# A change to a kernel

A Trainium2 kernel in raw Bass. Each change is traced through the code before it is run; then its result is given, and at the end why.

## The inputs

From the reference program:

~~~python
kernel_name = 'mk_gps_d1_gnn_r8_a39a78'
~~~

The reference program's inputs, by name, type and shape:

~~~text
x: float32 [6250, 256]
src: int32 [100000]
dst: int32 [100000]
L0_gnn_W: float32 [256, 256]
L0_gnn_conv_bias: float32 [256]
L0_gnn_ln_weight: float32 [256]
L0_gnn_ln_bias: float32 [256]
L0_gnn_prelu_a: float32 [1]
L0_mix_t: float32 [4]
L0_mix_w_qkv: float32 [256, 384]
L0_mix_mem_kv: float32 [2, 4, 32, 4]
L0_mix_w_out: float32 [128, 256]
L0_mix_b_out: float32 [256]
L0_mix_g_out: float32 [256]
L0_mix_g_pre: float32 [256]
L0_ffn_gamma: float32 [256]
L0_ffn_beta: float32 [256]
L0_ffn_Wr: float32 [256, 8]
L0_ffn_br: float32 [8]
L0_ffn_W1: float32 [8, 256, 512]
L0_ffn_b1: float32 [8, 512]
L0_ffn_W2: float32 [8, 512, 256]
L0_ffn_b2: float32 [8, 256]
~~~

## The kernel

This version passes the check below. Parts that the changes do not touch are left out, as marked.

~~~python
import concourse.bass as bass
from concourse import mybir
from contextlib import ExitStack
f32, i32, bf16, f16 = mybir.dt.float32, mybir.dt.int32, mybir.dt.bfloat16, mybir.dt.float16
i16 = mybir.dt.int16
ALU, ACT, AX = mybir.AluOpType, mybir.ActivationFunctionType, mybir.AxisListType
P = 128
N, E, D = 6250, 100000, 256
NX, HID, EPS = 8, 512, 1e-5
HEADS, DH, MEM = 4, 32, 4
KC = D // P
HC = HID // P
T = -(-N // P)
TAIL = N - (T - 1) * P
NP = T * P
GC = 4
GE = GC * P
NG = -(-E // GE)
GH = NG // 2
# ... lines 20 to 28 stand in the diff
DWB = (5, 5, 6, 7, 8, 8, 8, 9)
DW = max(DWB)
# ... lines 31 to 35 left out
GQ = NG - ND
FIRST = (1 - GQ) % 4
ZR = 6
WC = 2
NWC = -(-T // WC)
ACCW = N + P
assert ACCW >= (N // WIN + 1) * WIN and ND < GH and NG == 2 * GH and NG == 4 * T and NC % (2 * OHC) == 0 and T % 4 == 1
PADNODE = 8191
SW = -(-N // WIN)
NTILE = (2 * N + NX * (P - 1)) // P
NSTEP = NTILE + 1
assert (NTILE - 1) % 4 == 0
# ... lines 48 to 54 stand in the diff
PIECE = 250
NPIECE = N // PIECE
SPAN = 2 * PIECE
NSPAN = -(-N // SPAN)
assert NPIECE * PIECE == N
SLAB = 4 * P
NSLAB = -(-T // 4)
NPAIR = -(-T // 2)
def build(nc, a_x, a_src, a_dst, a_gw, a_cb, a_lnw, a_lnb, a_pre, a_wqkv, a_mk, a_mv, a_wout, a_bout,
          a_gout, a_gpre, a_gamma, a_beta, a_wr, a_br, a_w1, a_w2, a_b2, a_out):
    table = nc.dram_tensor("table", (N, D), f32, kind="Internal").ap()
    outside = nc.dram_tensor("outside", (P, NC), f32, kind="Internal").ap()
    ntable = nc.dram_tensor("ntable", (N, D + 2), f32, kind="Internal").ap()
    dflat = nc.dram_tensor("dflat", (NP,), f32, kind="Internal").ap()
    with ExitStack() as ctx:
        def sb(name, shape, dt=f32):
            return ctx.enter_context(nc.sbuf_tensor(name, shape, dt))
        def semaphore(phase, name):
            phase.append(nc.alloc_semaphore(name))
            return phase[-1]
# ... lines 75 to 77 left out
        R1 = sb("R1", [P, T * D])
        R2 = sb("R2", [P, KC * NP])
        R3 = sb("R3", [P, KC * ACCW])
        RG = sb("RG", [P, 4 * W1ROW])
        x_all = R1[:, 0:T * D].rearrange("p (t f) -> p t f", f=D)
        zT = R2[:, :].rearrange("p (k n) -> p k n", k=KC)
# ... lines 84 to 93 left out
        acc = R3[:, :].rearrange("p (k n) -> p k n", k=KC)
        grows = RG[:, 0:16 * D].rearrange("p (s f) -> p s f", f=D)
        dstrel = sb("dstrel", [P, NG + 1, GC])
# ... lines 97 to 102 left out
        srci = sb("srci", [P, NG, GC], i32)
        base_i = sb("base_i", [1, NG], i32)
        off_i = sb("off_i", [1, GC, GH], i32)
        first_i = sb("first_i", [1, GH], i32)
# ... lines 107 to 110 left out
        zrow = sb("zrow", [P, ZR, D])
        vsl = sb("vsl", [P, 2, P + 1])
        flag_i = sb("flag_i", [1, 1], i32)
        ident = sb("ident", [P, P])
        ones = sb("ones", [P, P])
# ... lines 116 to 122 stand in the diff
        beta = sb("beta", [P, KC])
        wr = sb("wr", [P, KC, NX])
# ... lines 125 to 133 left out
        deg = sb("deg", [P, T])
        dinv = sb("dinv", [P, T])
        rstd = sb("rstd", [P, T])
        zs_s = sb("zs_s", [P, T])
        zs_b = sb("zs_b", [P, T])
        cq = sb("cq", [P, T])
        x1s = sb("x1s", [P, T])
        x1b = sb("x1b", [P, T])
        ssq = sb("ssq", [P, T])
        sa = sb("sa", [P, T])
        sc = sb("sc", [P, T])
        sd = sb("sd", [P, T])
        slot = sb("slot", [P, 4, D])
# ... lines 147 to 154 left out
        ps = [ctx.enter_context(nc.psum_tensor(f"ps{i}", [P, 512], f32)) for i in range(8)]
        def window(k):
            return ps[k][:, 0:KC * WIN].rearrange("p (h w) -> p h w", h=KC)
        class Chain:
            def __init__(self, eng, s, start=0):
                self.eng, self.s, self.n = eng, s, start
            def done(self, ins):
# ... lines 162 to 188 stand in the diff
        least, cut, bad = (sb(name, [P, GC]) for name in ("least", "cut", "bad"))
        inblk = S_t[:, :, :, :].rearrange("p s c w -> p (s c w)")[:, 500:500 + P]
        isd = sb("isd", [P, 2])
        iokey_i = S_t[:, :, :, :].rearrange("p s c w -> p (s c w)").bitcast(i32)[:, 0:T * DW]
# ... lines 193 to 241 stand in the diff
                    (gpre[:, :], a_gpre.rearrange("(p k) -> p k", k=KC)),
                    (gamma[:, :], a_gamma.rearrange("(p k) -> p k", k=KC)),
# ... lines 244 to 247 left out
                    (gout[:, :], a_gout.unsqueeze(0).to_broadcast([P, D])),
                    (pre[:, :], a_pre.unsqueeze(0).to_broadcast([P, 1])),
                    (brr[:, :], a_br.unsqueeze(0).to_broadcast([P, NX])),
# ... lines 251 to 281 stand in the diff
                    if t >= UN:
                        act.wait_ge(sum_ok, t - UN + 1)
                    act.activation(slot[:, t % UN, :], x_all[:, t, :], ACT.Copy,
                                   accum_out=total_x[:, t:t + 1]).then_inc(sum_ok, 1)
                def squares(t, u):
                    act.wait_ge(sum_ok, t + (T + 2 - UN))
                    act.activation(slot[:, u, :], x_all[:, bass.ds(t, 1), :].rearrange("p a f -> p (a f)"),
                                   ACT.Square, bias=negmean[:, bass.ds(t, 1)],
                                   accum_out=ssq[:, bass.ds(t, 1)]).then_inc(sum_ok, 1)
                for t in range(T):
                    sums(t)
                act.wait_ge(sum_ok, T)
                act.activation(negmean, total_x, ACT.Copy, scale=-1.0 / D).then_inc(sum_ok, 1)
                act.wait_ge(sum_ok, T + 1)
                with nc.scalar.Fori(0, U) as i:
# ... lines 297 to 325 stand in the diff
                def step(ins):
                    nonlocal n
# ... lines 328 to 459 stand in the diff
                ch.done(nc.vector.tensor_tensor(bad[h, :], bad[h, :], cut[h, :], ALU.add))
                ch.done(nc.vector.scalar_tensor_tensor(cut[h, :], bad[h, :], -1e5, least[h, :], ALU.mult, ALU.add))
# ... lines 462 to 488 stand in the diff
                ch.done(nc.vector.tensor_scalar(slowT[:, ND:NG, :], dstrel[:, ND:NG, :], float(WIN), -1e6, ALU.is_lt,
                                                ALU.mult))
                ch.done(nc.vector.tensor_tensor(slowT, slowT, dT, ALU.add))
# ... lines 492 to 550 stand in the diff
        mrow = slotb[:, 0, 0:P]
# ... lines 552 to 591 left out
        def block_rows(b):
# ... lines 593 to 601 stand in the diff
            key_ok = semaphore(phase, "a_chunk_onehots")
# ... lines 603 to 613 left out
            v_ok = semaphore(phase, "a_values_copied")
# ... lines 615 to 634 left out
            xb_ok = semaphore(phase, "a_x_plus_norm")
# ... lines 636 to 645 left out
            def _(sp):
# ... lines 647 to 659 left out
                for q in range(-2, GQ - 2):
# ... lines 661 to 664 left out
                    if q == B1 + 6:
                        sp.wait_ge(dr_ok, 1)
                        sp.dma_start(dflat.rearrange("(t p) -> t p", p=P), ksl[0:T, 0, :]).then_inc(dr_out, 16)
                sp.wait_ge(dr_out, 16)
                sp.wait_ge(blk_t, NDB - 1)
                sp.dma_start(dall, dflat[0:N].unsqueeze(0).to_broadcast([P, N])).then_inc(da_in, 16)
                sp.wait_ge(pe_done, GQ - 2)
                sp.dma_start(gw, a_gw.rearrange("(k p) n -> p k n", p=P)).then_inc(late, 16)
                for dest, source in ((cbf, a_cb), (lnwf, a_lnw), (lnbf, a_lnb)):
                    sp.dma_start(dest[:, :], source.rearrange("(k p) -> p k", p=P),
                                 allow_slow_non_contiguous=True).then_inc(late, 16)
                sp.wait_ge(late, 16 * 4)
# ... lines 677 to 683 stand in the diff
                        s = 4 * ((q + FIRST) % 4) + c
                        nc.gpsimd.indirect_dma_start(
                            out=grows[:, s, :], out_offset=None, in_=table,
                            in_offset=bass.IndirectOffsetOnAxis(ap=srci[:, ND + q, c:c + 1], axis=0),
                        ).then_inc(got[s], 16)
# ... lines 689 to 752 left out
                def flip(t):
                    pe.wait_ge(q_n, t + 1)
                    if t >= 1:
                        pe.wait_ge(qt_ok, t)
                    nc.tensor.transpose(psT, ksl[:, t % 2, :], ident[:, :]).then_inc(qt_ps, 1)
# ... lines 758 to 885 left out
                def onehots(q):
                    if q >= 2:
                        v.wait_ge(pe_done, q - 1)
                    nc.vector.tensor_tensor(
                        S_t[:, q % 2, :, :], dstrel[:, ND + q, :].unsqueeze(2).to_broadcast([P, GC, WIN]),
                        iwin[:, 0:WIN].unsqueeze(1).to_broadcast([P, GC, WIN]), ALU.is_equal).then_inc(s_ok, 1)
# ... lines 892 to 1097 left out
        phase = []
# ... lines 1099 to 1208 left out
        NR = 4
# ... lines 1210 to 1226 left out
        phase = []
        with nc.Block(no_gpsimd_drain=True) as block:
# ... lines 1229 to 1237 left out
            af_ok = semaphore(phase, "r_affine_slab")
# ... lines 1239 to 1247 left out
            n_ok = semaphore(phase, "r_n_ready")
            keep = [semaphore(phase, f"r_n_kept{k}") for k in range(NR)]
# ... lines 1250 to 1255 left out
            pl = semaphore(phase, "r_pool_order")
# ... lines 1257 to 1261 left out
            inv_ok = semaphore(phase, "r_inverse_psum")
# ... lines 1263 to 1266 left out
            nw_ok = semaphore(phase, "r_row_weights_joined")
            psW = [ps[0], ps[1]]
# ... lines 1269 to 1276 stand in the diff
                def store_x1(h):
                    lo, hi = 4 * h, min(4 * h + 4, T)
                    sp.wait_ge(x_ok, -(-hi // 2))
                    if hi < T:
                        sp.dma_start(a_out[lo * P:hi * P, :].rearrange("(t p) f -> p t f", p=P),
                                     o_all[:, lo:hi, :]).then_inc(x1_out[h // W1H], 16)
                    else:
                        sp.dma_start(a_out[lo * P:N, :], o_all[0:TAIL, lo, :]).then_inc(x1_out[h // W1H], 16)
# ... lines 1285 to 1360 left out
                def flip(p):
                    pe.wait_ge(x_ok, p + 1)
                    if p >= 2:
                        pe.wait_ge(f_ok, p - 1)
                    for u, t in enumerate(pair(p)):
                        for k in range(KC):
                            last = nc.tensor.transpose(psF[p % 2][:, (KC * u + k) * P:(KC * u + k + 1) * P],
                                                       o_all[:, t, k * P:(k + 1) * P], ident[:, :])
                    last.then_inc(f_ps, 1)
# ... lines 1370 to 1677 left out
        phase = expert_phase
        with nc.Block(no_gpsimd_drain=True) as block:
            x_in = [semaphore(phase, f"e_x{k}") for k in range(4)]
# ... lines 1681 to 1709 left out
                def flip(t, s, turn):
                    pe.wait_ge(x_in[s], turn * 16 + 16)
                    pe.wait_ge(u_ok, t + 1)
                    for k in range(KC):
                        last = nc.tensor.transpose(psX[s % 2][:, k * P:(k + 1) * P], xr[:, s, k * P:(k + 1) * P],
                                                   ident[:, :])
                    last.then_inc(xt_ps, 1)
# ... lines 1717 to 1872 left out
~~~

## The check

Each version is built for the chip and then run in the instruction-level simulator with its race detector on. The run must end, and the outputs must be finite and agree with the reference within bounds. A version can fail by a data race, a semaphore race, a deadlock, NaN or inf, wrong values, a read of memory that it has not written, or a refusal by the build. The simulator fills memory that was never written with NaN and refuses most reads of bytes that still belong to an earlier tile.

## Change 1, to the kernel above

~~~diff
--- before.py
+++ after.py
@@ -20,9 +20,11 @@
 WIN = 96
 NC = NG * GC
 OHC = 14
-OHB = NC // OHC
+AHC = 28
+OHB = NC // AHC
 OHR = 4
-assert OHB % OHR == 0
+ECOL = E // P
+assert OHB % OHR == 0 and ECOL < NC and E - ECOL * P <= P
 DBLK = ((0, 27), (27, 38), (38, 46), (46, 53), (53, 59), (59, 65), (65, 70), (70, 75))
 ND = DBLK[-1][1]
 NDB = len(DBLK)
@@ -48,7 +50,6 @@
 IB = 7
 NB = 7
 assert 2 * T == 2 * NB * IB
-ZS = 16
 UN = 4
 U = T // UN
 W1ROW = KC * HID + HC
@@ -116,7 +117,6 @@
         tri = sb("tri", [P, P])
         iwin = sb("iwin", [P, P])
         valid = sb("valid", [P, 1])
-        negbig = sb("negbig", [P, 1])
         wqkv = sb("wqkv", [P, KC, 384])
         gpre = sb("gpre", [P, KC])
         gamma = sb("gamma", [P, KC])
@@ -162,27 +162,28 @@
                 self.n = self.n + 1
                 ins.then_inc(self.s, 1)
                 self.eng.wait_ge(self.s, self.n)
-        dst_ld = R3[:, 0:1024].bitcast(i32).rearrange("p (h e) -> p h e", h=2)
-        src_ld = R3[:, 1024:2048].bitcast(i32).rearrange("p (h e) -> p h e", h=2)
-        dstf = R3[:, 2048:3072].rearrange("p (h e) -> p h e", h=2)
-        relf = R3[:, 3072:4096].rearrange("p (h e) -> p h e", h=2)
-        srcf = R3[:, 4096:5120].rearrange("p (h e) -> p h e", h=2)
-        tmpf = R3[:, 5120:6144].rearrange("p (h e) -> p h e", h=2)
-        dT = R3[:, 6144:6144 + NC].rearrange("p (g c) -> p g c", c=GC)
-        dTi = R3[:, 7000:7000 + NC].bitcast(i32)
-        hiI = R3[:, 7800:7800 + NC].bitcast(i32)
-        loI = R3[:, 8600:8600 + NC].bitcast(i32)
-        hiB = R3[:, 9400:9400 + NC // 2].bitcast(bf16)
-        loB = R3[:, 9800:9800 + NC // 2].bitcast(bf16)
-        iox = RG[:, 0:P * OHC // 2].bitcast(bf16).rearrange("p (j c) -> p j c", c=OHC)
-        ohlo = [R2[:, 1250 * k:1250 * k + P * OHC // 2].bitcast(bf16).rearrange("p (j c) -> p j c", c=OHC)
+        zflat = zrow[:, :, :].rearrange("p s f -> p (s f)")
+        sflat = slot[:, :, :].rearrange("p s f -> p (s f)")
+        dst_ld = zflat[:, 0:1024].bitcast(i32).rearrange("p (h e) -> p h e", h=2)
+        dstf = zflat[:, 0:1024].rearrange("p (h e) -> p h e", h=2)
+        src_ld = R3[:, 0:1024].bitcast(i32).rearrange("p (h e) -> p h e", h=2)
+        srcf = R3[:, 0:1024].rearrange("p (h e) -> p h e", h=2)
+        ends = R3[:, 1024:1024 + NC].bitcast(i32)
+        hiI = R3[:, 2000:2000 + NC].bitcast(i32)
+        loI = R3[:, 3000:3000 + NC].bitcast(i32)
+        hiB = R3[:, 4000:4000 + NC // 2].bitcast(bf16)
+        loB = R3[:, 4500:4500 + NC // 2].bitcast(bf16)
+        relf = RG[:, 0:1024].rearrange("p (h e) -> p h e", h=2)
+        tmpf = sflat[:, 0:1024].rearrange("p (h e) -> p h e", h=2)
+        dT = RG[:, 2048:2048 + NC].rearrange("p (g c) -> p g c", c=GC)
+        slowT = RG[:, 2848:2848 + NC].rearrange("p (g c) -> p g c", c=GC)
+        iox = RG[:, 0:P * AHC // 2].bitcast(bf16).rearrange("p (j c) -> p j c", c=AHC)
+        ohlo = [R2[:, 2500 * k:2500 * k + P * AHC // 2].bitcast(bf16).rearrange("p (j c) -> p j c", c=AHC)
                 for k in range(OHR)]
-        ohhi = [R2[:, 1250 * k + 900:1250 * k + 900 + T * OHC // 2].bitcast(bf16).rearrange("p (j c) -> p j c", c=OHC)
+        ohhi = [R2[:, 2500 * k + 1800:2500 * k + 1800 + T * AHC // 2].bitcast(bf16).rearrange("p (j c) -> p j c", c=AHC)
                 for k in range(OHR)]
-        slowT = R3[:, 10200:10200 + NC].rearrange("p (g c) -> p g c", c=GC)
         zeroB = slotb[:, 0, 0:P // 2].bitcast(bf16)
-        zslot = RG[:, 0:ZS * D].rearrange("p (s f) -> p s f", s=ZS)
-        root3, val3, tmp3 = (RG[:, 3560 + 3 * T * k:3560 + 3 * T * (k + 1)] for k in range(3))
+        root3, val3, tmp3 = (RG[:, 3660 + 3 * T * k:3660 + 3 * T * (k + 1)] for k in range(3))
         negmean, total_x = sd[:, :], sa[:, :]
         iwin_i = slotb[:, 1, 0:P].bitcast(i32)
         cols = sb("cols", [P, 16])
@@ -193,49 +194,81 @@
         FULL = GH * GE
         TWICE = 2 * FULL - E
         assert 0 <= TWICE < GE
+        ZD, ZA = 3, 2
+        ZG = ZD + ZA
+        NZG = -(-(T - 1) // ZG)
+        def dve_tiles(g):
+            return [t for t in range(g * ZG, min(g * ZG + ZG, T)) if t % ZG < ZD]
+        def act_tiles(g):
+            return [t for t in range(g * ZG, min(g * ZG + ZG, T)) if t % ZG >= ZD]
+        def made(tiles, t):
+            return sum(len(tiles(g)) for g in range(t // ZG)) + len([u for u in tiles(t // ZG) if u <= t])
+        def pair(p):
+            return range(2 * p, min(2 * p + 2, T))
+        EARLY = 2
+        POOLED = 6
+        later = []
+        got = [semaphore(later, f"a_rows{k}") for k in range(16)]
         phase = []
         with nc.Block(no_gpsimd_drain=True) as block:
             pads = semaphore(phase, "p_pads")
+            w_end = semaphore(phase, "p_edge_ends_in")
             d_in = semaphore(phase, "p_dst_in")
             e_in = semaphore(phase, "p_src_in")
-            st_sum = semaphore(phase, "p_variance")
-            st_inv = semaphore(phase, "p_stat_inverse")
-            st_ok = semaphore(phase, "p_stats_ready")
             x_in = [semaphore(phase, f"p_x_in{k}") for k in range(7)]
             w_in = semaphore(phase, "p_weights_in")
-            const = semaphore(phase, "p_const")
+            iw_ok = semaphore(phase, "p_iota")
+            id_ok = semaphore(phase, "p_identity")
+            blk_in = semaphore(phase, "p_block_masks")
+            twice = semaphore(phase, "p_doubles_padded")
             dv = semaphore(phase, "p_dve_order")
             pl = semaphore(phase, "p_pool_order")
-            rel_ok = semaphore(phase, "p_rel_ready")
+            iox_ok = semaphore(phase, "p_wide_iota")
+            hi_ok = semaphore(phase, "p_tile_numbers")
+            hb_ok = semaphore(phase, "p_tile_numbers_short")
+            cast_ok = semaphore(phase, "p_edges_cast")
             tr_ok = semaphore(phase, "p_transposed")
             tr_ev = semaphore(phase, "p_transposed_copied")
-            bt_ok = semaphore(phase, "p_base_transposed")
+            rt_ok = semaphore(phase, "p_offsets_transposed")
+            rel_ev = semaphore(phase, "p_offsets_copied")
             least_ok = semaphore(phase, "p_chunk_least")
             first_ok = semaphore(phase, "p_block_first")
+            rel_ok = semaphore(phase, "p_offsets_ready")
+            col_ok = semaphore(phase, "p_bases_ready")
+            bt_ok = semaphore(phase, "p_base_transposed")
             oh_ok = semaphore(phase, "p_onehots_ready")
             oh_free = semaphore(phase, "p_onehots_free")
             deg_ok = semaphore(phase, "p_deg_ready")
             slow_ok = semaphore(phase, "p_outside_ready")
             slow_out = semaphore(phase, "p_outside_stored")
-            root_in = semaphore(phase, "p_root_in")
-            root_ok = semaphore(phase, "p_root_done")
+            sum_ok = semaphore(phase, "p_sums")
+            p_in = semaphore(phase, "p_product_in")
+            p_root = semaphore(phase, "p_product_root")
             aff_ok = semaphore(phase, "p_affine_ready")
-            z_ok = semaphore(phase, "p_z_ready")
-            sum_ok = semaphore(phase, "p_sums")
-            iox_ok = semaphore(phase, "p_wide_iota")
+            val_ok = semaphore(phase, "p_values_ready")
+            root_ok = semaphore(phase, "p_roots_ready")
+            inv_ok = semaphore(phase, "p_inverse_roots")
+            zd_ok = semaphore(phase, "p_z_by_vector")
+            za_ok = semaphore(phase, "p_z_by_scalar")
+            tw = semaphore(phase, "p_table_written")
             zt_ps = semaphore(phase, "p_zT_psum")
             zt_ok = semaphore(phase, "p_zT_copied")
-            tw = [semaphore(phase, f"p_table{k}") for k in range(4)]
+            own_p = semaphore(phase, "p_own_rows_by_pool")
             @block.sync
             def _(sp):
+                sp.dma_start(ends[:, 0:ECOL], a_dst[0:P * ECOL].rearrange("(p e) -> p e", e=ECOL)).then_inc(w_end, 16)
                 for src_, dst_, sem_ in ((a_dst, dst_ld, d_in), (a_src, src_ld, e_in)):
                     for h, at in enumerate((0, E - FULL)):
                         sp.dma_start(dst_[0:GH, h, :], src_[at:at + FULL].rearrange("(p e) -> p e", e=GE)).then_inc(sem_, 16)
-                sp.wait_ge(pads, 1)
+                    if sem_ is d_in:
+                        sp.wait_ge(pads, 1)
+                        sp.dma_start(ends[0:E - P * ECOL, ECOL:ECOL + 1],
+                                     a_dst[P * ECOL:E].rearrange("(p e) -> p e", e=1)).then_inc(w_end, 16)
                 for k in range(7):
                     lo, hi = 7 * k, min(7 * k + 7, T - 1)
                     sp.dma_start(x_all[:, lo:hi, :],
                                  a_x[lo * P:hi * P, :].rearrange("(t p) f -> p t f", p=P)).then_inc(x_in[k], 16)
+                sp.wait_ge(pads, 2)
                 sp.dma_start(x_all[0:TAIL, T - 1, :], a_x[(T - 1) * P:N, :]).then_inc(x_in[6], 16)
                 for d_, s_ in (
                     (wqkv[:, :, :], a_wqkv.rearrange("(k p) n -> p k n", p=P)),
@@ -251,31 +284,39 @@
                     (mk[:, :], a_mk), (mvv[:, :], a_mv),
                 ):
                     sp.dma_start(d_, s_).then_inc(w_in, 16)
+                for g in range(NZG):
+                    lo, hi = g * ZG, min(g * ZG + ZG, T - 1)
+                    sp.wait_ge(zd_ok, made(dve_tiles, hi - 1))
+                    sp.wait_ge(za_ok, made(act_tiles, hi - 1))
+                    sp.dma_start(table[lo * P:hi * P, :].rearrange("(t p) f -> p t f", p=P),
+                                 x_all[:, lo:hi, :]).then_inc(tw, 16)
+                sp.wait_ge(zd_ok, made(dve_tiles, T - 1))
+                sp.wait_ge(za_ok, made(act_tiles, T - 1))
+                sp.dma_start(table[(T - 1) * P:N, :], x_all[0:TAIL, T - 1, :]).then_inc(tw, 16)
                 sp.wait_ge(slow_ok, 1)
                 sp.dma_start(outside, slowT.rearrange("p g c -> p (g c)")).then_inc(slow_out, 16)
-                def write(q, h):
-                    sp.wait_ge(z_ok, q * 4 + 4)
-                    sp.dma_start(table[bass.ds(q * (4 * P), 4 * P), :].rearrange("(t p) f -> p t f", p=P),
-                                 zslot[:, 4 * h:4 * h + 4, :]).then_inc(tw[h], 16)
-                with nc.sync.Fori(0, T // ZS) as i:
-                    for h in range(4):
-                        write(i * 4 + h, h)
-                sp.wait_ge(z_ok, T)
-                sp.dma_start(table[(T - 1) * P:N, :], zslot[0:TAIL, 0, :]).then_inc(tw[0], 16)
-                for h in range(4):
-                    sp.wait_ge(tw[h], 16 * (T // ZS + (1 if h == 0 else 0)))
+                sp.wait_ge(slow_out, 16)
+                sp.wait_ge(tw, 16 * (NZG + 1))
+                sp.wait_ge(w_in, 16 * 12)
             @block.scalar
             def _(act):
-                for n, dest in enumerate((dT, dstrel, srci)):
+                act.wait_ge(iw_ok, 1)
+                act.activation(iox[:, :, :], iwin[:, :].unsqueeze(2).to_broadcast([P, P, AHC]),
+                               ACT.Copy).then_inc(iox_ok, 1)
+                act.wait_ge(hi_ok, 1)
+                act.activation(hiB, hiI, ACT.Copy).then_inc(hb_ok, 1)
+                h = slice(0, GH)
+                act.wait_ge(e_in, 16 * 2)
+                act.activation(srcf[h, :, :], src_ld[h, :, :], ACT.Copy).then_inc(cast_ok, 1)
+                act.wait_ge(twice, 1)
+                act.activation(dstf[h, :, :], dst_ld[h, :, :], ACT.Copy).then_inc(cast_ok, 1)
+                def turned_out(dest, bank, h):
+                    return act.activation(dest[:, h * GH:(h + 1) * GH, :].rearrange("p g c -> p c g"),
+                                          ps[bank][:, 0:GC * GH].rearrange("p (c g) -> p c g", c=GC), ACT.Copy)
+                for n, dest in enumerate((srci, dT)):
                     for h in range(2):
                         act.wait_ge(tr_ok, 2 * n + h + 1)
-                        act.activation(dest[:, h * GH:(h + 1) * GH, :].rearrange("p g c -> p c g"),
-                                       ps[2 * n + h][:, 0:GC * GH].rearrange("p (c g) -> p c g", c=GC),
-                                       ACT.Copy).then_inc(tr_ev, 1)
-                    if n == 0:
-                        act.wait_ge(const, 3)
-                        act.activation(iox[:, :, :], iwin[:, :].unsqueeze(2).to_broadcast([P, P, OHC]),
-                                       ACT.Copy).then_inc(iox_ok, 1)
+                        turned_out(dest, 2 * n + h, h).then_inc(tr_ev, 1)
                 def sums(t):
                     if t % 7 == 0 and t // 7 < 7:
                         act.wait_ge(x_in[t // 7], 16 * (2 if t // 7 == 6 else 1))
@@ -297,29 +338,27 @@
                     for u in range(UN):
                         squares(i * UN + u, u)
                 squares(T - 1, 0)
-                act.wait_ge(root_in, 1)
-                act.activation(root3[:, 0:2 * T], val3[:, 0:2 * T], ACT.Sqrt).then_inc(root_ok, 1)
-                act.wait_ge(root_in, 2)
-                act.activation(root3[:, 2 * T:3 * T], deg[:, :], ACT.Sqrt).then_inc(root_ok, 1)
+                act.wait_ge(p_in, 1)
+                act.activation(zs_s[:, :], zs_b[:, :], ACT.Sqrt).then_inc(p_root, 1)
                 act.wait_ge(aff_ok, 1)
-                def z_tiles(q, h, turn):
-                    if not (isinstance(turn, int) and turn == 0):
-                        act.wait_ge(tw[h], turn * 16)
-                        act.wait_ge(zt_ps, q * 4 - 12)
-                    for u in range(4):
-                        act.activation(zslot[:, 4 * h + u, :],
-                                       x_all[:, bass.ds(q * 4 + u, 1), :].rearrange("p a f -> p (a f)"),
-                                       ACT.Identity, bias=zs_b[:, bass.ds(q * 4 + u, 1)],
-                                       scale=zs_s[:, bass.ds(q * 4 + u, 1)]).then_inc(z_ok, 1)
-                for h in range(4):
-                    z_tiles(h, h, 0)
-                with nc.scalar.Fori(1, T // ZS) as i:
-                    for h in range(4):
-                        z_tiles(i * 4 + h, h, i)
-                act.wait_ge(tw[0], T // ZS * 16)
-                act.wait_ge(zt_ps, T - ZS)
-                act.activation(zslot[:, 0, :], x_all[:, T - 1, :], ACT.Identity, bias=zs_b[:, T - 1:T],
-                               scale=zs_s[:, T - 1:T]).then_inc(z_ok, 1)
+                for g in range(NZG):
+                    for t in act_tiles(g):
+                        act.activation(x_all[:, t, :], x_all[:, t, :], ACT.Identity, bias=zs_b[:, t:t + 1],
+                                       scale=zs_s[:, t:t + 1]).then_inc(za_ok, 1)
+                act.wait_ge(val_ok, 1)
+                act.activation(root3, val3, ACT.Sqrt).then_inc(root_ok, 1)
+                def turned_z(p):
+                    n = len(pair(p)) * P
+                    act.wait_ge(zt_ps, p + 1)
+                    act.activation(zT[:, :, 2 * p * P:2 * p * P + n],
+                                   ps[p % 4][:, 0:KC * n].rearrange("p (k n) -> p k n", k=KC), ACT.Copy).then_inc(zt_ok, 1)
+                for p in range(NPAIR // 2):
+                    turned_z(p)
+                for h in range(2):
+                    act.wait_ge(rt_ok, h + 1)
+                    turned_out(dstrel, 4 + h, h).then_inc(rel_ev, 1)
+                for p in range(NPAIR // 2, NPAIR):
+                    turned_z(p)
             @block.gpsimd
             def _(pool):
                 n = 0
@@ -328,132 +367,180 @@
                     n += 1
                     ins.then_inc(pl, 1)
                     pool.wait_ge(pl, n)
+                step(nc.gpsimd.iota(iwin_i, pattern=[[1, P]], base=0, channel_multiplier=0))
+                step(nc.gpsimd.tensor_copy(iwin[:, :], iwin_i))
+                pool.sem_inc(iw_ok, 1)
                 step(nc.gpsimd.memset(ident[:, :], 0.0))
                 step(nc.gpsimd.affine_select(out=ident[:, :], in_=ident[:, :], compare_op=ALU.not_equal, fill=1.0,
                                              base=0, pattern=[[-1, P]], channel_multiplier=1))
-                pool.sem_inc(const, 1)
+                pool.sem_inc(id_ok, 1)
+                pool.wait_ge(d_in, 16 * 2)
+                nc.gpsimd.memset(dst_ld[0:1, 1, 0:TWICE], PADNODE).then_inc(twice, 1)
                 step(nc.gpsimd.memset(ones[:, :], 1.0))
                 step(nc.gpsimd.memset(inblk, 0.0))
                 for a, b in DBLK:
                     step(nc.gpsimd.tensor_copy(inblk[:, a:b], ident[:, a:a + 1].to_broadcast([P, b - a])))
                 step(nc.gpsimd.affine_select(out=isd[:, 0:1], in_=ones[:, 0:1], compare_op=ALU.is_gt, fill=0.0,
                                              base=ND, pattern=[[0, 1]], channel_multiplier=-1))
-                pool.sem_inc(const, 1)
                 step(nc.gpsimd.memset(isd[:, 1:2], 1.0))
                 for _, g1, d in reversed(RUNS):
                     step(nc.gpsimd.affine_select(out=isd[:, 1:2], in_=isd[:, 1:2], compare_op=ALU.is_ge,
                                                  fill=float(-(-WIN // d)), base=-g1, pattern=[[0, 1]], channel_multiplier=1))
-                step(nc.gpsimd.iota(iwin_i, pattern=[[1, P]], base=0, channel_multiplier=0))
-                step(nc.gpsimd.tensor_copy(iwin[:, :], iwin_i))
-                pool.sem_inc(const, 1)
+                pool.sem_inc(blk_in, 1)
                 step(nc.gpsimd.affine_select(out=tri[:, :], in_=ones[:, :], compare_op=ALU.is_gt, fill=0.0,
                                              base=0, pattern=[[1, P]], channel_multiplier=-1))
                 step(nc.gpsimd.affine_select(out=valid[:, :], in_=ones[:, 0:1], compare_op=ALU.is_gt, fill=0.0,
                                              base=TAIL, pattern=[[0, 1]], channel_multiplier=-1))
                 step(nc.gpsimd.iota(iokey_i, pattern=[[1, T * DW]], base=0, channel_multiplier=0))
                 step(nc.gpsimd.tensor_copy(iokey[:, :], iokey_i))
-                pool.sem_inc(const, 1)
-                var, two = sc[:, :], slice(0, 2 * T)
-                pool.wait_ge(sum_ok, 2 * T + 1)
-                step(nc.gpsimd.tensor_scalar(var, ssq[:, :], 1.0 / D, None, ALU.mult))
-                step(nc.gpsimd.tensor_scalar(val3[:, 0:T], var, EPS, None, ALU.add))
-                pool.sem_inc(st_sum, 1)
-                pool.wait_ge(st_inv, 1)
-                step(nc.gpsimd.tensor_tensor(val3[:, T:2 * T], val3[:, T:2 * T], var, ALU.mult))
-                step(nc.gpsimd.tensor_scalar(val3[:, T:2 * T], val3[:, T:2 * T], float(D), 1e-24, ALU.mult, ALU.max))
-                pool.sem_inc(root_in, 1)
                 pool.wait_ge(w_in, 16 * 12)
                 for k in range(KC):
                     step(nc.gpsimd.tensor_scalar(wqkv[:, k, :], wqkv[:, k, :], gpre[:, k:k + 1], None, ALU.mult))
-                step(nc.gpsimd.tensor_scalar(negbig[:, :], valid[:, :], 1e30, -1e30, ALU.mult, ALU.add))
-                pool.wait_ge(st_inv, 2)
-                step(nc.gpsimd.tensor_tensor(tmp3[:, two], root3[:, two], root3[:, two], ALU.mult))
-                step(nc.gpsimd.tensor_tensor(tmp3[:, two], tmp3[:, two], val3[:, two], ALU.mult))
-                step(nc.gpsimd.tensor_scalar(tmp3[:, two], tmp3[:, two], -0.5, 1.5, ALU.mult, ALU.add))
+                pool.wait_ge(inv_ok, 1)
+                step(nc.gpsimd.tensor_tensor(tmp3, root3, root3, ALU.mult))
+                step(nc.gpsimd.tensor_tensor(tmp3, tmp3, val3, ALU.mult))
+                step(nc.gpsimd.tensor_scalar(tmp3, tmp3, -0.5, 1.5, ALU.mult, ALU.add))
                 step(nc.gpsimd.tensor_tensor(rstd[:, :], root3[:, 0:T], tmp3[:, 0:T], ALU.mult))
+                step(nc.gpsimd.tensor_tensor(cq[:, :], root3[:, T:2 * T], tmp3[:, T:2 * T], ALU.mult))
+                step(nc.gpsimd.tensor_tensor(dinv[:, :], root3[:, 2 * T:3 * T], tmp3[:, 2 * T:3 * T], ALU.mult))
                 step(nc.gpsimd.tensor_tensor(x1b[:, :], negmean, rstd[:, :], ALU.mult))
-                step(nc.gpsimd.tensor_tensor(cq[:, :], root3[:, T:2 * T], tmp3[:, T:2 * T], ALU.mult))
-                pool.sem_inc(st_ok, 1)
                 step(nc.gpsimd.tensor_scalar(x1s[:, :], rstd[:, :], 1.0, None, ALU.add))
+                step(nc.gpsimd.tensor_tensor(sc[:, :], deg[:, :], dinv[:, :], ALU.mult))
                 step(nc.gpsimd.tensor_scalar(cq[:, :], cq[:, :], float(D) ** 0.5, None, ALU.mult))
-                pool.wait_ge(aff_ok, 1)
-                step(nc.gpsimd.tensor_tensor(sc[:, :], deg[:, :], dinv[:, :], ALU.mult))
                 step(nc.gpsimd.tensor_tensor(cq[:, :], cq[:, :], sc[:, :], ALU.mult))
-                pool.wait_ge(slow_out, 16)
-                nc.gpsimd.memset(acc[:, :, N:ACCW], 0.0).then_inc(pl, 1)
-                def own_rows(t):
-                    pool.wait_ge(zt_ok, t + 5)
-                    nc.gpsimd.tensor_copy(acc[:, :, bass.ds(t * P, P)], zT[:, :, bass.ds(t * P, P)]).then_inc(pl, 1)
-                with nc.gpsimd.Fori(0, U) as i:
-                    for u in range(0, UN, 2):
-                        own_rows(i * UN + u)
-                pool.wait_ge(zt_ok, T + 4)
-                nc.gpsimd.tensor_copy(acc[:, :, (T - 1) * P:N], zT[:, :, (T - 1) * P:N]).then_inc(pl, 1)
-                pool.wait_ge(pl, n + 2 + U * UN // 2)
+                step(nc.gpsimd.memset(acc[:, :, N:ACCW], 0.0))
+                for p in range(POOLED):
+                    pool.wait_ge(zt_ok, p + 1)
+                    nc.gpsimd.tensor_copy(acc[:, :, 2 * p * P:(2 * p + 2) * P],
+                                          zT[:, :, 2 * p * P:(2 * p + 2) * P]).then_inc(own_p, 1)
+                pool.wait_ge(tw, 16 * (NZG + 1))
+                pool.wait_ge(tr_ev, 2)
+                pool.wait_ge(rt_ok, 2)
+                pool.wait_ge(col_ok, 1)
+                for q in range(EARLY):
+                    for c in range(GC):
+                        s = 4 * ((q + FIRST) % 4) + c
+                        nc.gpsimd.indirect_dma_start(
+                            out=grows[:, s, :], out_offset=None, in_=table,
+                            in_offset=bass.IndirectOffsetOnAxis(ap=srci[:, ND + q, c:c + 1], axis=0),
+                        ).then_inc(got[s], 16)
+                pool.wait_ge(own_p, POOLED)
             @block.tensor
             def _(pe):
                 pe.sem_inc(oh_free, OHR)
-                pe.sem_inc(zt_ok, 4)
-                pe.wait_ge(const, 1)
-                for n, arr in enumerate((dstf, relf, srcf)):
-                    if n == 1:
-                        pe.wait_ge(const, 2)
-                        pe.wait_ge(least_ok, 1)
-                        nc.tensor.matmul(ps[6][0:GH, 500:501], inblk[0:GH, 0:GH], least[0:GH, 0:1], start=True,
-                                         stop=True).then_inc(first_ok, 1)
-                    pe.wait_ge(rel_ok, n + 1)
+                pe.wait_ge(id_ok, 1)
+                for n, arr in enumerate((srcf, dstf)):
+                    pe.wait_ge(cast_ok, n + 1)
                     for h in range(2):
                         for c in range(GC):
                             last = nc.tensor.transpose(ps[2 * n + h][:, c * GH:(c + 1) * GH],
                                                        arr[0:GH, h, c * P:(c + 1) * P], ident[0:GH, 0:GH])
                         last.then_inc(tr_ok, 1)
-                pe.wait_ge(rel_ok, 4)
-                for k in range(4):
-                    nc.tensor.transpose(ps[6][0:1, k * GH:(k + 1) * GH], cols[0:GH, k:k + 1], ident[0:GH, 0:GH])
-                pe.wait_ge(tr_ev, 1)
-                for k in range(GC + 1):
-                    last = nc.tensor.transpose(ps[0][0:1, k * GH:(k + 1) * GH], cols[0:GH, 4 + k:5 + k],
-                                               ident[0:GH, 0:GH])
-                last.then_inc(bt_ok, 1)
                 pe.wait_ge(oh_ok, 1)
                 nc.tensor.matmul(ps[7][:, 0:T], zeroB, zeroB[:, 0:T], start=True, stop=False)
                 with nc.tensor.Fori(0, OHB // OHR) as i:
                     for k in range(OHR):
                         pe.wait_ge(oh_ok, i * OHR + (k + 2))
-                        for c in range(OHC):
+                        for c in range(AHC):
                             last = nc.tensor.matmul(ps[7][:, 0:T], ohlo[k][:, :, c], ohhi[k][:, :, c],
                                                     start=False, stop=False)
                         last.then_inc(oh_free, 1)
                 nc.tensor.matmul(ps[7][:, 0:T], zeroB, zeroB[:, 0:T], start=False, stop=True).then_inc(deg_ok, 1)
-                def flip(t, u):
-                    pe.wait_ge(z_ok, t + 1)
-                    pe.wait_ge(zt_ok, t + 1)
-                    for k in range(KC):
-                        last = nc.tensor.transpose(ps[u % 4][:, k * P:(k + 1) * P], zslot[:, u, k * P:(k + 1) * P],
-                                                   ident[:, :])
+                def flip(p):
+                    pe.wait_ge(zd_ok, made(dve_tiles, pair(p)[-1]))
+                    pe.wait_ge(za_ok, made(act_tiles, pair(p)[-1]))
+                    if p >= 4:
+                        pe.wait_ge(zt_ok, p - 3)
+                    n = len(pair(p)) * P
+                    for u, t in enumerate(pair(p)):
+                        for k in range(KC):
+                            last = nc.tensor.transpose(ps[p % 4][:, k * n + u * P:k * n + (u + 1) * P],
+                                                       x_all[:, t, k * P:(k + 1) * P], ident[:, :])
                     last.then_inc(zt_ps, 1)
-                with nc.tensor.Fori(0, T // ZS) as i:
-                    for u in range(ZS):
-                        flip(i * ZS + u, u)
-                flip(T - 1, 0)
+                pe.wait_ge(tr_ev, 4)
+                for p in range(8):
+                    flip(p)
+                pe.wait_ge(blk_in, 1)
+                pe.wait_ge(least_ok, 1)
+                nc.tensor.matmul(ps[6][0:GH, 500:501], inblk[0:GH, 0:GH], least[0:GH, 0:1], start=True,
+                                 stop=True).then_inc(first_ok, 1)
+                for p in range(8, 12):
+                    flip(p)
+                pe.wait_ge(rel_ok, 1)
+                for h in range(2):
+                    for c in range(GC):
+                        last = nc.tensor.transpose(ps[4 + h][:, c * GH:(c + 1) * GH], relf[0:GH, h, c * P:(c + 1) * P],
+                                                   ident[0:GH, 0:GH])
+                    last.then_inc(rt_ok, 1)
+                for p in range(12, 18):
+                    flip(p)
+                pe.wait_ge(col_ok, 1)
+                for k in range(4):
+                    nc.tensor.transpose(ps[6][0:1, k * GH:(k + 1) * GH], cols[0:GH, k:k + 1], ident[0:GH, 0:GH])
+                for k in range(GC + 1):
+                    last = nc.tensor.transpose(ps[7][0:1, k * GH:(k + 1) * GH], cols[0:GH, 4 + k:5 + k],
+                                               ident[0:GH, 0:GH])
+                last.then_inc(bt_ok, 1)
+                for p in range(18, NPAIR):
+                    flip(p)
             @block.vector
             def _(v):
+                nc.vector.memset(ends[:, ECOL:NC], PADNODE).then_inc(pads, 1)
                 nc.vector.memset(x_all[:, T - 1, :], 0.0).then_inc(pads, 1)
                 nc.vector.memset(dstrel[:, NG, :], -1.0)
                 nc.vector.memset(zeroB, 0.0).then_inc(oh_ok, 1)
                 ch = Chain(v, dv)
-                v.wait_ge(d_in, 16 * 2)
                 h = slice(0, GH)
-                ch.done(nc.vector.memset(dst_ld[0:1, 1, 0:TWICE], PADNODE))
-                ch.done(nc.vector.tensor_copy(dstf[h, :, :], dst_ld[h, :, :]))
-                v.sem_inc(rel_ok, 1)
-                ch.done(nc.vector.tensor_reduce(cols[h, 0:2], dstf[h, :, :], AX.X, ALU.min))
+                v.wait_ge(w_end, 16 * 2)
+                ch.done(nc.vector.tensor_scalar(hiI, ends, 7, None, ALU.arith_shift_right))
+                v.sem_inc(hi_ok, 1)
+                ch.done(nc.vector.tensor_scalar(loI, ends, P - 1, None, ALU.bitwise_and))
+                ch.done(nc.vector.tensor_copy(loB, loI))
+                v.wait_ge(hb_ok, 1)
+                v.wait_ge(iox_ok, 1)
+                def onehots(m, k):
+                    v.wait_ge(oh_free, m + 1)
+                    lo = loB[:, bass.ds(m * AHC, AHC)].unsqueeze(1)
+                    hi = hiB[:, bass.ds(m * AHC, AHC)].unsqueeze(1)
+                    nc.vector.tensor_tensor(ohlo[k], lo.to_broadcast([P, P, AHC]), iox, ALU.is_equal)
+                    nc.vector.tensor_tensor(ohhi[k], hi.to_broadcast([P, T, AHC]), iox[:, 0:T, :],
+                                            ALU.is_equal).then_inc(oh_ok, 1)
+                with nc.vector.Fori(0, OHB // OHR) as i:
+                    for k in range(OHR):
+                        onehots(i * OHR + k, k)
+                v.wait_ge(sum_ok, 2 * T + 1)
+                ve, norm = val3[:, 0:T], val3[:, T:2 * T]
+                nc.vector.tensor_scalar(sc[:, :], ssq[:, :], 1.0 / D, None, ALU.mult)
+                ch.done(nc.vector.tensor_scalar(ve, ssq[:, :], 1.0 / D, EPS, ALU.mult, ALU.add))
+                ch.done(nc.vector.reciprocal(norm, ve))
+                ch.done(nc.vector.tensor_tensor(norm, norm, sc[:, :], ALU.mult))
+                ch.done(nc.vector.tensor_scalar(norm, norm, float(D), 1e-24, ALU.mult, ALU.max))
+                v.wait_ge(cast_ok, 2)
                 ch.done(nc.vector.tensor_reduce(least[h, :], dstf[h, 0, :].rearrange("p (c e) -> p c e", c=GC), AX.X,
                                                 ALU.min))
                 v.sem_inc(least_ok, 1)
-                ch.done(nc.vector.tensor_scalar(relf[h, 1, :], dstf[h, 1, :], cols[h, 1:2], None, ALU.subtract))
+                v.wait_ge(deg_ok, 1)
+                prod, inv, fix = zs_b[:, :], zs_s[:, :], sc[:, :]
+                ch.done(nc.vector.scalar_tensor_tensor(prod, ps[7][:, 0:T], 1.0, ve, ALU.add, ALU.mult))
+                v.sem_inc(p_in, 1)
+                nc.vector.tensor_scalar(deg[:, :], ps[7][:, 0:T], 1.0, None, ALU.add)
+                ch.done(nc.vector.tensor_scalar(val3[:, 2 * T:3 * T], ps[7][:, 0:T], 1.0, None, ALU.add))
+                v.sem_inc(val_ok, 1)
+                v.wait_ge(p_root, 1)
+                ch.done(nc.vector.reciprocal(inv, inv))
+                ch.done(nc.vector.tensor_tensor(fix, inv, inv, ALU.mult))
+                ch.done(nc.vector.tensor_tensor(fix, fix, prod, ALU.mult))
+                ch.done(nc.vector.tensor_scalar(fix, fix, -0.5, 1.5, ALU.mult, ALU.add))
+                ch.done(nc.vector.tensor_tensor(inv, inv, fix, ALU.mult))
+                ch.done(nc.vector.tensor_tensor(zs_b[:, :], negmean, zs_s[:, :], ALU.mult))
+                v.sem_inc(aff_ok, 1)
+                for g in range(NZG):
+                    for t in dve_tiles(g):
+                        nc.vector.tensor_scalar(x_all[:, t, :], x_all[:, t, :], zs_s[:, t:t + 1], zs_b[:, t:t + 1],
+                                                ALU.mult, ALU.add).then_inc(zd_ok, 1)
                 v.wait_ge(first_ok, 1)
                 ch.done(nc.vector.tensor_copy(cols[h, 8:9], ps[6][0:GH, 500:501]))
+                ch.done(nc.vector.tensor_reduce(cols[h, 0:2], dstf[h, :, :], AX.X, ALU.min))
                 ch.done(nc.vector.tensor_scalar(cols[h, 4:8], least[h, :], cols[h, 8:9], None, ALU.subtract))
                 ch.done(nc.vector.tensor_scalar(bad[h, :], cols[h, 4:8], 0.0, None, ALU.is_lt))
                 ch.done(nc.vector.tensor_scalar(cut[h, :], cols[h, 4:8], float(DLIM), None, ALU.is_gt))
@@ -462,27 +549,21 @@
                 ch.done(nc.vector.tensor_scalar(cut[h, :], cut[h, :], cols[h, 0:1], isd[h, 0:1], ALU.subtract,
                                                 ALU.mult))
                 ch.done(nc.vector.tensor_scalar(cut[h, :], cut[h, :], cols[h, 0:1], None, ALU.add))
+                nc.vector.tensor_scalar(relf[h, 1, :], dstf[h, 1, :], cols[h, 1:2], None, ALU.subtract)
                 for c in range(GC):
                     last = nc.vector.tensor_scalar(relf[h, 0, c * P:(c + 1) * P], dstf[h, 0, c * P:(c + 1) * P],
                                                    cut[h, c:c + 1], None, ALU.subtract)
                 ch.done(last)
                 v.sem_inc(rel_ok, 1)
-                v.wait_ge(e_in, 16 * 2)
-                ch.done(nc.vector.tensor_copy(srcf[h, :, :], src_ld[h, :, :]))
-                v.sem_inc(rel_ok, 1)
+                v.wait_ge(root_ok, 1)
+                ch.done(nc.vector.reciprocal(root3, root3))
+                v.sem_inc(inv_ok, 1)
                 ch.done(nc.vector.tensor_scalar(tmpf[h, :, :], dstf[h, :, :], float(N), None, ALU.is_lt))
                 ch.done(nc.vector.tensor_tensor(tmpf[h, :, :], tmpf[h, :, :], relf[h, :, :], ALU.mult))
                 ch.done(nc.vector.tensor_reduce(cols[h, 2:4], tmpf[h, :, :], AX.X, ALU.max))
-                v.wait_ge(const, 3)
                 ch.done(nc.vector.tensor_tensor(cols[h, 2:3], cols[h, 2:3], isd[h, 1:2], ALU.mult))
-                v.sem_inc(rel_ok, 1)
-                v.wait_ge(tr_ev, 2)
-                dflat = dT.rearrange("p g c -> p (g c)")
-                ch.done(nc.vector.tensor_copy(dTi, dflat))
-                ch.done(nc.vector.tensor_scalar(hiI, dTi, 7, None, ALU.arith_shift_right))
-                ch.done(nc.vector.tensor_scalar(loI, dTi, P - 1, None, ALU.bitwise_and))
-                ch.done(nc.vector.tensor_copy(hiB, hiI))
-                ch.done(nc.vector.tensor_copy(loB, loI))
+                v.sem_inc(col_ok, 1)
+                v.wait_ge(rel_ev, 2)
                 v.wait_ge(tr_ev, 4)
                 for g0, g1, d in RUNS:
                     nc.vector.tensor_scalar(slowT[:, g0:g1, :], dstrel[:, g0:g1, :], float(d), -1e6, ALU.is_lt, ALU.mult)
@@ -492,59 +573,15 @@
                 v.sem_inc(slow_ok, 1)
                 v.wait_ge(bt_ok, 1)
                 ch.done(nc.vector.tensor_copy(base_i[0:1, :], ps[6][0:1, 0:NG]))
-                ch.done(nc.vector.tensor_scalar(off_i[0:1, :, :].rearrange("p c g -> p (c g)"), ps[0][0:1, 0:GC * GH], 0.0,
+                ch.done(nc.vector.tensor_scalar(off_i[0:1, :, :].rearrange("p c g -> p (c g)"), ps[7][0:1, 0:GC * GH], 0.0,
                                                 float(DLIM), ALU.max, ALU.min))
-                ch.done(nc.vector.tensor_copy(first_i[0:1, :], ps[0][0:1, GC * GH:(GC + 1) * GH]))
+                ch.done(nc.vector.tensor_copy(first_i[0:1, :], ps[7][0:1, GC * GH:(GC + 1) * GH]))
                 ch.done(nc.vector.tensor_reduce(small[0:1, 0:1], ps[6][0:1, NG:2 * NG], AX.X, ALU.max))
                 ch.done(nc.vector.tensor_scalar(flag_i[0:1, :], small[0:1, 0:1], float(WIN), None, ALU.is_ge))
-                v.wait_ge(iox_ok, 1)
-                def onehots(m, k):
-                    v.wait_ge(oh_free, m + 1)
-                    lo = loB[:, bass.ds(m * OHC, OHC)].unsqueeze(1)
-                    hi = hiB[:, bass.ds(m * OHC, OHC)].unsqueeze(1)
-                    nc.vector.tensor_tensor(ohlo[k], lo.to_broadcast([P, P, OHC]), iox, ALU.is_equal)
-                    nc.vector.tensor_tensor(ohhi[k], hi.to_broadcast([P, T, OHC]), iox[:, 0:T, :],
-                                            ALU.is_equal).then_inc(oh_ok, 1)
-                with nc.vector.Fori(0, OHB // OHR - 2) as i:
-                    for k in range(OHR):
-                        onehots(i * OHR + k, k)
-                v.wait_ge(st_sum, 1)
-                ch.done(nc.vector.reciprocal(val3[:, T:2 * T], val3[:, 0:T]))
-                v.sem_inc(st_inv, 1)
-                for k in range(OHR):
-                    onehots(OHB - 2 * OHR + k, k)
-                v.wait_ge(root_ok, 1)
-                ch.done(nc.vector.reciprocal(root3[:, 0:2 * T], root3[:, 0:2 * T]))
-                v.sem_inc(st_inv, 1)
-                for k in range(OHR):
-                    onehots(OHB - OHR + k, k)
-                v.wait_ge(deg_ok, 1)
-                inv, fix = root3[:, 2 * T:3 * T], tmp3[:, 2 * T:3 * T]
-                ch.done(nc.vector.tensor_scalar(deg[:, :], ps[7][:, 0:T], 1.0, None, ALU.add))
-                v.sem_inc(root_in, 1)
-                v.wait_ge(root_ok, 2)
-                ch.done(nc.vector.reciprocal(inv, inv))
-                ch.done(nc.vector.tensor_tensor(fix, inv, inv, ALU.mult))
-                ch.done(nc.vector.tensor_tensor(fix, fix, deg[:, :], ALU.mult))
-                ch.done(nc.vector.tensor_scalar(fix, fix, -0.5, 1.5, ALU.mult, ALU.add))
-                ch.done(nc.vector.tensor_tensor(dinv[:, :], inv, fix, ALU.mult))
-                v.wait_ge(st_ok, 1)
-                ch.done(nc.vector.tensor_tensor(zs_s[:, :], rstd[:, :], dinv[:, :], ALU.mult))
-                ch.done(nc.vector.tensor_tensor(zs_b[:, :], x1b[:, :], dinv[:, :], ALU.mult))
-                v.sem_inc(aff_ok, 1)
-                v.wait_ge(slow_out, 16)
-                def keep(t, u):
-                    v.wait_ge(zt_ps, t + 1)
-                    nc.vector.tensor_copy(zT[:, :, bass.ds(t * P, P)],
-                                          ps[u][:, 0:D].rearrange("p (k n) -> p k n", k=KC)).then_inc(zt_ok, 1)
-                with nc.vector.Fori(0, U) as i:
-                    for u in range(UN):
-                        if u % 2 == 1:
-                            v.wait_ge(zt_ps, i * UN + (u + 1))
-                            nc.vector.tensor_copy(acc[:, :, bass.ds((i * UN + u) * P, P)],
-                                                  ps[u][:, 0:D].rearrange("p (k n) -> p k n", k=KC))
-                        keep(i * UN + u, u)
-                keep(T - 1, 0)
+                for p in range(POOLED, NPAIR):
+                    lo, hi = 2 * p * P, min((2 * p + 2) * P, N)
+                    v.wait_ge(zt_ok, p + 1)
+                    nc.vector.tensor_copy(acc[:, :, lo:hi], zT[:, :, lo:hi])
         over(phase)
         rs = cq
         negM = small[:, 1:2]
@@ -593,9 +630,8 @@
             return adj[b % 2][:, T - KC:T, :]
         def block_of(m):
             return next(b for b, (g0, g1) in enumerate(DBLK) if m < g1 * GC)
-        phase = []
+        phase = later
         with nc.Block(no_gpsimd_drain=True) as block:
-            got = [semaphore(phase, f"a_rows{k}") for k in range(16)]
             pe_done = semaphore(phase, "a_group_multiplied")
             s_ok = semaphore(phase, "a_onehots")
             acc_ok = semaphore(phase, "a_group_added")
@@ -677,7 +713,7 @@
                 sp.wait_ge(da_in, 16)
             @block.gpsimd
             def _(pool):
-                for q in range(GQ):
+                for q in range(EARLY, GQ):
                     if q >= 4:
                         pool.wait_ge(pe_done, q - 3)
                     for c in range(GC):
@@ -1269,8 +1305,6 @@
             psF = [ps[2], ps[3]]
             ident16 = ident[:, :].bitcast(bf16)
             turned = zrow[:, 0:4, :].rearrange("p (s t) f -> p s (t f)", s=2)
-            def pair(p):
-                return range(2 * p, min(2 * p + 2, T))
             psL, psR, psC8, psI = ps[4], ps[5], ps[6], ps[7]
             @block.sync
             def _(sp):
~~~

### Trace

1. Diff in order.
   - Constants: AHC=28, OHB=784/28=28, ECOL=781; ZS and `negbig` go.
   - Aliases: dst_ld/dstf move to `zrow`; src_ld/srcf, ends, hi/lo arrays sit in R3; relf, iox, dT, slowT, root3/val3/tmp3 in RG; tmpf in `slot`; one-hots in R2.
   - Semaphores: new set; `got` moves to `later`.
   - sync: loads `ends`, stores table from x_all, then slowT.
   - scalar: casts, Sqrt, z in place, zT copies from ps[0..3], dstrel from ps[4..5].
   - gpsimd: iota first, pad memset, Newton step, own rows, 8 early gathers.
   - tensor: transposes, degree in ps[7], flips, ps[6]/ps[7] small transposes.
   - vector: degree split, product root, z, offsets, acc copies.
   - Later phases: `phase = later`, gathers from q=2, `pair` moved up.

2. Sizes. T=49, TAIL=106, NG=196, GH=98, NC=784, TWICE=352, E-ECOL*P=32. In R3: src 0:1024, ends 1024:1808, hiI 2000:2784, loI 3000:3784, hiB 4000:4392, loB 4500:4892, all disjoint. In RG (4*1028=4112 words): iox 0:1792, relf 0:1024, dT 2048:2832, slowT 2848:3632, roots 3660:4101. In R2 the last one-hot ends at 7500+1800+686=9986 of 12544. `zrow` has 1536 words and `slot` 1024, enough for 1024 each. The only overlaps are relf over iox and grows over several.

3. Is every byte of `ends` written before its read? Columns 0:781 come by DMA, 781:784 from the memset with `pads`=1, and 32 elements of column 781 by DMA after `sp.wait_ge(pads, 1)`. Vector waits `w_end` 32, the full total of both DMAs, which matches the Trainium skill's DMA page: only full counts prove landing. PADNODE 8191 gives hi 63, outside 0..48, so it adds no degree. Each edge counts once.

4. Casts in place: dstf and dst_ld share bytes, four bytes to four bytes at the same position. The pad memset waits `d_in` 32 and increments `twice`; scalar waits `twice`. `cast_ok` 1 is srcf, 2 is dstf, from one in-order engine; PE transposes srcf then dstf, and `(srci, dT)` matches. Early gathers wait `tr_ev` 2, which is srci complete.

5. Degree loop. `oh_free` begins at 4. Trip m=0 needs 1; m=4 needs 5, that is PE done with slot 0; m=27 needs 28 and 4+24 is reached. PE waits i*4+k+2: 2 first, 16 for m=14, 29 last; vector supplies 1 (zeroB) plus 28. hiB comes from scalar under `hb_ok`, iox under `iox_ok`. Values up to 127 are exact in bf16.

6. Statistics. `sum_ok` reaches 49+1+49=99=2T+1, the value vector waits for, so slot and x reads are over before tmpf or z writes. prod=(count+1)*ve has one PSUM input. Scalar takes its root into zs_s; vector inverts, refines with prod, and only then overwrites zs_b with negmean*zs_s. This is rstd*dinv. Padding rows have x=0, ve=EPS, deg=1, all finite. `sc` passes to gpsimd only after `inv_ok`. A deg write without an increment precedes a chained op on the same strict FIFO engine, and gpsimd reads it after that.

7. z and table. NZG=10; group 0 has vector tiles 0,1,2 and scalar tiles 3,4; group 9 has 45,46,47, with 48 scalar. Totals are 30 and 19. Group 0 store waits 3 and 2; group 5 waits 18 and 12; group 9 waits 30 and 18; the tail waits 30 and 19. Eleven stores raise `tw` to 176, the value gpsimd and sync wait for. No intermediate `tw` value is used.

8. Flips. Pair p uses ps[p%4], columns up to 511. p=0 waits `tr_ev` 4, so the edge transposes have left banks 0..3. p=4 needs `zt_ok` 1, p=17 needs 14, p=24 needs 21: each is the copy of p-4. Pair 24 has n=128, and zT ends at 6272=NP.

9. Deadlock? Scalar stops after pair 11 for `rt_ok`. PE needs only `zt_ok` 8 for flip 11, then `rel_ok`, which vector gives after `first_ok`; `first_ok` comes after flip 7. Flips 12..15 need at most 12. Flip 16 needs 13, which scalar reaches after `rt_ok`. `col_ok` needs `root_ok`, which scalar gives before any zT copy. `bt_ok` follows flip 17. The order closes.

10. Banks. ps[6] column 500 is read after `first_ok`; PE rewrites ps[6] and ps[7] after `col_ok`, which follows vector's reads of both. ps[4] and ps[5] are read after `rt_ok`. No two engines share a bank unordered.

11. Early gathers. FIRST=(1-121)%4=0, so slots 0..7 cover RG 0:2048: iox and relf. relf's PE reads end at `rt_ok` 2; vector's last relf read (tmpf) precedes `col_ok`; iox reads precede that in vector order. dT at 2048 is untouched. Gathers still in flight at block end increment `got`, which sits in `later`, not in the list given to `over(phase)`. The next phase starts at q=2, whose slots 8..15 overlay dT and slowT; sync has waited `slow_out` 16.

12. acc. Gpsimd covers 0:1536, vector 1536:6250, the memset 6250:6378, in both halves. Writes over srcf, ends and hi/lo come after `zt_ok`, downstream of their last readers. Gpsimd's wait on `own_p` 6 and the block end close the phase.

13. x_all now holds z, where before it kept x. Does a later phase read x there? x1s and x1b still suit plain x, and "a_x_plus_norm" lies in omitted lines. R1 to R3 and RG take about 168 KB of about 208. `adj` has two buffers viewed up to T rows, and R1 is exactly 2*T*P words, while R2 and R3 hold zT and acc; an overlay there would already destroy x. The deciding lines are left out, so no fault is shown by the printed ones. The same holds for any other use of `negbig`.

14. Forecast: counts, banks and aliases all close. The riskiest new access in print is the early gather into RG 0:2048, closed by `pool.wait_ge(col_ok, 1)` with `pool.wait_ge(rt_ok, 2)`. The remaining doubt is a hidden reader of x in x_all, which would give wrong values. The version is expected to pass.

Verdict before the run: it passes the check (chance of passing: 71 in 100).

### Result

The version passed the check. It also gave the right result on a Trainium2 chip.

## Why change 1 passed

A near version failed with a data race:

~~~text
RaceCondition: Single-core race (core 0)
WRITE(R1) without proper synchronization with prior op WRITE(R1) which is DVE instruction #2, but this WRITE is only synchronized with DVE instructions through #1. The current op is SDMA packets on HWDGE queue of SP (qSPDynamicHW) engines 0,1 (#13 on engine 0).
Prior Instruction I-890 : DVE Memset out=[dt.float32@R1_set+12288:[[12544, 128], [1, 256]]] mode=Const constant=0  update:S[p_pads]++1
[cut]
~~~

From that version to this one:

~~~diff
--- before.py
+++ after.py
@@ -51,5 +51,4 @@
 NB = 7
 assert 2 * T == 2 * NB * IB
-ZS = 16
 UN = 4
 U = T // UN
@@ -119,5 +118,4 @@
         iwin = sb("iwin", [P, P])
         valid = sb("valid", [P, 1])
-        negbig = sb("negbig", [P, 1])
         wqkv = sb("wqkv", [P, KC, 384])
         gpre = sb("gpre", [P, KC])
@@ -271,4 +269,5 @@
                     sp.dma_start(x_all[:, lo:hi, :],
                                  a_x[lo * P:hi * P, :].rearrange("(t p) f -> p t f", p=P)).then_inc(x_in[k], 16)
+                sp.wait_ge(pads, 2)
                 sp.dma_start(x_all[0:TAIL, T - 1, :], a_x[(T - 1) * P:N, :]).then_inc(x_in[6], 16)
                 for d_, s_ in (
@@ -418,4 +417,5 @@
                 pool.wait_ge(tr_ev, 2)
                 pool.wait_ge(rt_ok, 2)
+                pool.wait_ge(col_ok, 1)
                 for q in range(EARLY):
                     for c in range(GC):
~~~

The easiest place to break is the last tile of `x_all`. Vector zeroes it with `nc.vector.memset(x_all[:, T - 1, :], 0.0).then_inc(pads, 1)`, and SP then loads the 106 real rows over it. The change puts another memset first, on `ends`, which also increments `pads`. A count of 1 now proves only the `ends` memset, where before the change it proved the tile memset. The added `sp.wait_ge(pads, 2)` restores the order; without it a late memset could zero the loaded rows.

The near version lacks that line. Its message names the pair: the `p_pads` memset at offset 12288, which is 48*256, is DVE instruction #2, while the SP DMA is ordered only through #1. "engines 0,1" fits the tail load: by the Trainium skill's DMA page, k is the largest divisor of 106 up to 16, which is 2. The rule comes from the message and the code: a wait covers only the increments it counts.

The other added line, `pool.wait_ge(col_ok, 1)`, orders Vector's last read of `relf` before the early gathers overwrite RG 0:2048. `rt_ok` covers only PE's reads of it. The printed part of the message names only the `pads` race, and no run shown leaves out that line alone.

The trace in hindsight. The forecast was right, but no step tested the pair that the near run broke on. Step 3 used `pads` only for `ends`; the tail load and `sp.wait_ge(pads, 2)` were never traced. Step 11, with the `col_ok` wait, did close the other line that differs.

Step 11 is false in "q=2, whose slots 8..15": q=2 fills slots 8 to 11, RG 2048:3072, and q=3 fills 12 to 15. Its conclusion stands, since both come after sync's `slow_out` wait.

Step 2 is false in "The only overlaps are relf over iox and grows over several": `zT` also covers the one-hots in R2, `acc` covers the staging arrays in R3, and `tmpf` lies on `slot`. Steps 6 and 12 deal with `slot` and `acc`, but no step checks `zT`; that overlap is safe because each scalar copy into `zT` waits on `zt_ps`, which PE raises only after its degree matmuls.

Step 13 rested on left-out lines and on inference about `adj`. The result shows that no hidden reader of x in `x_all`, and no hidden use of `negbig`, breaks this check or the chip run.

To carry over. When a new increment is put ahead of an old one on the same semaphore, recheck every existing wait on it: the old count may now prove a different instruction, as `pads` at 1 did here.
